# A change to a kernel

A Trainium2 kernel in Tile. Each change is traced through the code before it is run; then its result is given, and at the end why.

## The kernel

This version passes the check below. Parts that the changes do not touch are left out, as marked.

~~~python
import numpy as np
import concourse.bass as bass
import concourse.tile as tile
from concourse import mybir
from concourse.bass import ds
F32 = mybir.dt.float32
FR = mybir.dt.float32r
F16 = mybir.dt.float16
BF = mybir.dt.bfloat16
I32 = mybir.dt.int32
AF = mybir.ActivationFunctionType
ALU = mybir.AluOpType
AX = mybir.AxisListType
ET = mybir.EngineType
N = 6250
D = 256
NT = 49
NP = NT * 128
E = 200000
NG = 98
NGP = 104
NCP = NGP * 16
ROWC = 13
NSUB = 2 * NG
TROW = 264
TPAD = 6400
SENT = N
BIG = 1.0e30
WG = tuple(int(np.ceil(11.1 * (g + 1) / NG)) + 2 for g in range(NG))
WMAX = max(WG)
WIN = 113
AOFF = WIN - 1
ADUM = 6400
AROWS = ADUM + 256
COMB = ((74, 98), (50, 74), (23, 50), (10, 23), (0, 10))
NB = len(COMB)
PAIRS = tuple(((0,) if p == 24 else (47 - 2 * p, 48 - 2 * p)) for p in range(25))
MB = ((0, 10), (10, 18), (18, 23), (23, 24), (24, 25))
MBG = tuple(g0 for g0, _ in COMB)
MROW = tuple(128 * PAIRS[p1 - 1][0] for _, p1 in MB)
ROUND = ((0, 10), (10, 20), (20, 25))
RT = tuple(sum(len(PAIRS[p]) for p in range(*r)) for r in ROUND)
REG = tuple(128 * (t + 1) for t in RT)
NSLOT = tuple(t + 7 for t in RT)
XROW = 1282
HID = 1024
NEXP = 8
def rows_of(v):
    return np.ascontiguousarray(np.repeat(v.reshape((4, 4) + v.shape[1:]).swapaxes(0, 1).reshape(v.shape), 8, axis=0))
# ... lines 50 to 83 left out
COFF, CONSTS = host_consts()
# ... lines 85 to 172 left out
class Plan:
    LAT = dict(T=500, S=400, V=300, P=200, D=0)
    switch = 1300
    def __init__(self, kinds):
        self.free, self.jobs, self.events = {}, [], {}
        self.kinds = kinds
        self.slots = {n: 0 for names in kinds.values() for n in names}
        self.n, self.new, self.used, self.log = 0, [], {}, None
        self.table = "e"
        self.got = {k: names[0] for k, names in kinds.items()}
    def spawn(self, job, rank, at=0):
        self.n += 1
        self.jobs.append(dict(job=job, rank=(rank, self.n), base=at, top=at, want=None, dead=False))
# ... lines 186 to 276 left out
class K:
    def __init__(self, ctx, nc, tc, A, out):
        self.ctx, self.nc, self.tc, self.A, self.out = ctx, nc, tc, A, out
        ec = ctx.enter_context
        self.cst = ec(tc.tile_pool(name="cst", bufs=1))
        self.ps = ec(tc.tile_pool(name="ps", bufs=1, space=bass.MemoryType.PSUM))
        self.dr = ec(tc.tile_pool(name="dr", bufs=1, space=bass.MemoryType.DRAM))
        self.plan = Plan(dict(zh=["zh0", "zh1"], aT=["aT0", "aT1"], nu=["nu"], sm=["s0", "s1", "s2"], d=["s1", "s2"], tl=["tl0", "tl1", "tl2"]))
    def c(self, name):
        lo, hi = COFF[name]
        return self.cs[:, lo:hi]
    def bank(self, name):
        return self.ps.tile([128, 512], F32, name=self.plan.got[name], bufs=1)
    def split(self, src, hi, lo, n):
        yield "S", 90 + n
        self.nc.scalar.activation(hi, src, AF.Copy)
        yield "V", 70 + 1.05 * n
        self.nc.vector.tensor_tensor(lo, src, hi.bitcast(F32) if hi.dtype == FR else hi, op=ALU.subtract)
    def rstd(self, wk, out, var, n, name):
        nc = self.nc
        v = wk.tile([128, n], F32, name=name + "_v")
        y = wk.tile([128, n], F32, name=name + "_y")
        t = wk.tile([128, n], F32, name=name + "_t")
# ... lines 300 to 303 left out
        yield "S", 130
        nc.scalar.activation(y, y, AF.Exp, scale=-0.5)
        yield "V", 80
        nc.vector.tensor_tensor(t, y, y, op=ALU.mult)
# ... lines 308 to 311 left out
    def first(self, wk):
        nc, A, cst, dr = self.nc, self.A, self.cst, self.dr
        V, S = nc.vector, nc.scalar
        S.preload_act_table_set("natural_log_exp_and_others")
        self.cs = cst.tile([128, CONSTS.shape[1]], F32, name="cs")
        self.ones = cst.tile([128, 128], F32, name="ones")
        V.memset(self.ones, 1.0)
        self.rs = cst.tile([128, NT], F32, name="rs")
        self.nmr = cst.tile([128, NT], F32, name="nmr")
        self.tab = dr.tile([TPAD, TROW], F32, name="tab")
        self.xt = dr.tile([NT, 128, 512], F32, name="xt")
        self.acc = dr.tile([AROWS, 264], F32, name="acc")
        self.fp = dr.tile([NSUB, 264], F32, name="fp")
        self.at = dr.tile([NGP, 36, 512], F32, name="at")
        self.grec = dr.tile([128, NGP, 56], I32, name="grec")
        self.reld = dr.tile([NCP * 128], F16, name="reld")
        self.mrow = dr.tile([NCP, 386], BF, name="mrow")
        self.mrefd = dr.tile([128, NG + 1, 2], F32, name="mrefd")
        self.base = dr.tile([NP, D], F32, name="base")
        self.iow = cst.tile([128, WMAX, 2], F16, name="iow")
        self.rel2 = cst.tile([128, NSUB], F32, name="rel2")
        self.mref = cst.tile([128, NG + 1, 2], F32, name="mref")
        self.flag = cst.tile([1, 1], I32, name="flag")
        self.est = cst.tile([128, 4, D], FR, name="estk")
        self.ad = cst.tile([128, 2], F32, name="ad")
        self.invs = cst.tile([128, 1], F32, name="invs")
        self.on2 = cst.tile([96, 256], FR, name="on2")
        self.wdd = dr.tile([NEXP, 128, 4096], F16, name="wdd")
        self.reg = [dr.tile([NEXP * REG[r] + 128, XROW], F32, name=f"reg{r}") for r in range(len(ROUND))]
        self.jk = cst.tile([128, 256], F32, name="junk")
        self.sw, self.sh, self.yi = (cst.tile([128, 1], F32, name=k) for k in ("sw", "shd", "yi"))
    def p_weights(self, wk):
        nc, A = self.nc, self.A
        V, S, PE = nc.vector, nc.scalar, nc.tensor
        W = wk.tile([128, 2, D], F32, name="Wn", bufs=1)
        WT = wk.tile([128, 2, D], F32, name="WTn", bufs=1)
        acol = wk.tile([128, 2, 2], F32, name="acol", bufs=1)
# ... lines 349 to 353 left out
        sq = wk.tile([128, 512], F32, name="sq", bufs=1)
        ss = wk.tile([128, 2], F32, name="ss", bufs=1)
        Wf = W.rearrange("p a b -> p (a b)")
        yield "V", 600
        V.scalar_tensor_tensor(sq, Wf, 1.0, Wf, op0=ALU.mult, op1=ALU.mult, accum_out=ss[:, 0:1])
        yield "V", 80
        sq2 = wk.tile([128, 2], F32, name="sq2", bufs=1)
        V.scalar_tensor_tensor(sq2, acol[:, 0, :], 1.0, acol[:, 0, :], op0=ALU.mult, op1=ALU.mult, accum_out=ss[:, 1:2])
        ab = wk.tile([128, 2, 8], F32, name="ab", bufs=1)
# ... lines 363 to 366 left out
        t = wk.tile([128, 4], F32, name="p2t", bufs=1)
        b = wk.tile([128, 1], I32, name="p2b", bufs=1)
        sc = wk.tile([128, 1], F32, name="sc", bufs=1)
# ... lines 370 to 376 left out
        S.activation(t[:, 3:4], t[:, 2:3], AF.Ln)
        S.activation(t[:, 3:4], t[:, 3:4], AF.Exp, scale=0.5)
        for j in range(2):
            yield "V", 80
            V.tensor_scalar(ab[:, j, :], self.c("hm")[:, 8 * j:8 * j + 8], acol[:, 0, j:j + 1], None, op0=ALU.mult)
        yield "V", 300
        V.tensor_single_scalar(b, t[:, 3:4].bitcast(I32), 0x7F800000, op=ALU.bitwise_and)
        V.tensor_scalar(self.invs, b.bitcast(F32), 2.0 ** -14, None, op0=ALU.mult)
        V.reciprocal(sc, self.invs)
        we = wk.tile([128, 2, 264], F32, name="we", bufs=1)
        for m in range(2):
# ... lines 388 to 396 left out
        self.weh = wk.tile([128, 2, 264], FR, name="weh", bufs=1)
        self.wel = wk.tile([128, 2, 264], FR, name="wel", bufs=1)
        yield from self.split(we, self.weh, self.wel, 528)
        yield ("set", "we")
    def p_stats(self, wk):
        nc, V = self.nc, self.nc.vector
        for b in range(7):
            if b >= 3:
                yield ("ev", [("tab", t) for t in range(7 * b - 21, 7 * b - 14)])
            x = wk.tile([128, 7, D], F32, name="x7", bufs=3)
            yield "D", 600, "i"
            nc.sync.dma_start(x, self.A["x"][896 * b:896 * b + 896, :].rearrange("(k p) f -> p k f", p=128))
            yield ("set", ("x", b), 4000)
            self.plan.spawn(self.p_batch(wk, b, x), b)
    def p_batch(self, wk, b, x):
        V = self.nc.vector
        yield ("ev", ("x", b))
        st = wk.tile([128, 7, 2], F32, name="st", bufs=3)
        bs = wk.tile([128, 7, 6], F32, name="bs", bufs=3)
# ... lines 416 to 421 left out
        sl = slice(7 * b, 7 * b + 7)
# ... lines 423 to 427 left out
    def p_tile(self, wk, t, x):
        nc = self.nc
        V, S, PE = nc.vector, nc.scalar, nc.tensor
        yield ("get", "tl")
        xn = wk.tile([128, D], F32, name="xn", bufs=3)
        yield "S", 310
        S.activation(xn, x, AF.Identity, bias=self.nmr[:, t:t + 1], scale=self.rs[:, t:t + 1])
        yield ("get", "zh")
        pt = self.bank("zh")
# ... lines 437 to 439 left out
        xb = wk.tile([128, 2, 2, 128], FR, name="xb", bufs=3)
# ... lines 441 to 454 left out
        row = wk.tile([128, TROW], F32, name="row", bufs=3)
# ... lines 456 to 462 left out
    def p_encoder(self, wk):
        nc, A = self.nc, self.A
        V, S = nc.vector, nc.scalar
        est = wk.tile([128, D], F32, name="est", bufs=1)
        esa = wk.tile([128, D], F32, name="esa", bufs=1)
# ... lines 468 to 473 left out
        eh = wk.tile([128, D], FR, name="eh", bufs=1)
        el = wk.tile([128, D], F32, name="el", bufs=1)
        yield "V", 340
        V.tensor_tensor(est, est, esa, op=ALU.add)
# ... lines 478 to 485 left out
    def p_index(self, wk):
        nc, A = self.nc, self.A
        V, S, P = nc.vector, nc.scalar, nc.gpsimd
        dci = wk.tile([128, 6 * ROWC], I32, name="dci", bufs=1)
        cfs = wk.tile([128, NSUB], I32, name="cfs", bufs=1)
        sbr = wk.tile([128, NSUB], I32, name="sbr", bufs=1)
        pms = wk.tile([128, NSUB], F32, name="pms", bufs=1)
        wl = wk.tile([128, ROWC], F32, name="wl", bufs=1)
        nb, nm = NB - 1, len(MBG) - 1
        bi = wk.tile([1, 2 * nb + nm], I32, name="bi", bufs=1)
# ... lines 496 to 502 left out
        self.id16 = self.cst.tile([128, 128], F16, name="id16")
        yield "V", 100
        V.tensor_copy(self.id16, self.c("ident"))
        yield ("set", "ix", 4000)
        yield ("ev", "ix")
        yield "V", 900
        V.memset(self.mref, 0.0)
        V.tensor_copy(self.iow, self.c("iota")[:, 0:WMAX, None].to_broadcast([128, WMAX, 2]))
        V.tensor_tensor(self.rel2, sbr, cfs, op=ALU.subtract)
        V.tensor_tensor(self.rel2, self.rel2, pms, op=ALU.subtract)
        on2 = self.ones[0:96, 0:1].to_broadcast([96, 256])
        V.tensor_scalar(self.on2, on2, 1.0, None, op0=ALU.mult)
        z = wk.tile([128, 264], F32, name="z264", bufs=1)
# ... lines 516 to 519 left out
        dc = wk.tile([128, 6, ROWC], F32, name="dcf", bufs=1)
        tmp = wk.tile([128, 4, 2, ROWC], F32, name="tmpb", bufs=1)
# ... lines 522 to 532 left out
        bf = wk.tile([1, 2 * nb + nm], F32, name="bf", bufs=1)
# ... lines 534 to 540 left out
    def p_block(self, wk, t):
        nc, A = self.nc, self.A
        V, S, P = nc.vector, nc.scalar, nc.gpsimd
        bk = wk.tile([128, 528], I32, name="m_x", bufs=2)
        gr = wk.tile([128, 8, 56], I32, name="m_qp", bufs=2)
        ar = wk.tile([96, 512], F32, name="m_y", bufs=2)
# ... lines 547 to 558 left out
        rq = wk.tile([128, 128], F16, name="m_rq", bufs=1)
        mt = wk.tile([128, 386], BF, name="m_xn", bufs=1)
        yield "V", 200
        V.tensor_tensor(rq, di, dc(3), op=ALU.subtract)
# ... lines 563 to 567 left out
        eq = wk.tile([128, 2, 8, 16], F32, name="m_at", bufs=1)
# ... lines 569 to 572 left out
        V.tensor_tensor(eq, eq, self.c("side").rearrange("p (n c) -> p n c", n=2)[:, :, None, :].to_broadcast([128, 2, 8, 16]), op=ALU.mult)
        vm = gr[:, :, 32:48].bitcast(BF).rearrange("p g (n c) -> p n g c", n=2)
        yield "V", 200
        V.tensor_scalar(vm, eq, BIG, -BIG, op0=ALU.mult, op1=ALU.add)
# ... lines 577 to 590 left out
        ne = wk.tile([128, 128], F32, name="n_jk", bufs=1)
        yield "V", 200
        V.scalar_tensor_tensor(ne[:, 0:127], di[:, 1:128], 0.0, di[:, 0:127], op0=ALU.add, op1=ALU.is_lt, accum_out=self.bad[:, t:t + 1])
        hl = wk.tile([96, 2, 512], FR, name="m_xT", bufs=1)
# ... lines 595 to 601 left out
    def p_blocks(self, wk, ts):
# ... lines 603 to 606 left out
        if ts[-1] == 0:
            yield ("ev", [("pb", t) for t in range(ROWC)])
            V = self.nc.vector
# ... lines 610 to 619 left out
    def prologue(self, mx):
        self.dc = mx.tile([128, 6 * ROWC], I32, name="dc", bufs=1)
        self.bad = self.cst.tile([128, 20], F32, name="bad")
        with self.tc.tile_pool(name="su", bufs=2, side="right") as wk:
# ... lines 624 to 632 left out
    def edge_pools(self, wk, mx):
        self.wk = wk
        self.ld, self.gt, self.st, self.oh, self.gi = {}, {}, {}, {}, {}
        self.npair = 0
        self.at4 = [self.wk.tile([128, 512], FR, name=f"at4{k}", bufs=1) for k in range(2)]
        z = mx.tile([128, 264], F32, name="m_x1", bufs=1)
        self.nc.vector.memset(z, 0.0)
        self.nc.scalar.dma_start(self.acc.rearrange("(p a) f -> p a f", p=128), z[:, None, :].to_broadcast([128, AROWS // 128, 264]))
        for t in self.at4:
            self.nc.vector.tensor_scalar(t, self.ones[:, 0:1].to_broadcast([128, 512]), self.c("one2"), None, op0=ALU.mult)
    def e_loads(self):
        nc, wk = self.nc, self.wk
        t3 = self.tab.bitcast(F16).rearrange("n (s f) -> s n f", s=2)[:, :, 0:256]
        for i in range(NG):
# ... lines 647 to 653 left out
            rb = wk.tile([128, 2048], F16, name="rb", bufs=2)
            mk = wk.tile([128, 386], BF, name="mk", bufs=3)
            hw = wk.tile([128, 4, 256], F16, name="hw", bufs=2)
# ... lines 657 to 668 left out
    def e_index(self):
        for i in range(NG):
            g = NG - 1 - i
            yield ("ev", ("pb", g // 8))
            if i >= 6:
                yield ("ev", [("sx", i - 6), ("st", i - 6, 0), ("st", i - 6, 1)])
            gi = self.wk.tile([128, 56], I32, name="gi", bufs=6)
            yield "D", 600, "i"
            self.nc.sync.dma_start(gi, self.grec[:, g, :])
            self.gi[i] = gi
            yield ("set", ("gi", i), 2300)
    def e_gather(self):
        nc, wk = self.nc, self.wk
        for i in range(NG):
            yield ("ev", ("gi", i))
            for s in (1, 0):
# ... lines 685 to 687 left out
                G = wk.tile([128, 8, TROW], F32, name="G", bufs=6)
# ... lines 689 to 711 left out
    def e_done(self, i, n):
        yield ("ev", [("pr", k) for k in range(n - 7, n + 1)])
        yield ("set", ("sc", i))
    def e_pair(self, i, q, j, n):
        nc, wk = self.nc, self.wk
        V, S, PE = nc.vector, nc.scalar, nc.tensor
        at4, rb, mk, hw, _ = self.ld[i]
        if j == 0:
            oht = wk.tile([128, 512], F16, name="oht", bufs=2)
            self.oh[i, q] = oht
            yield "V", 263
            V.tensor_scalar(oht.rearrange("p (c e) -> p c e", c=4), rb.rearrange("p (c q e) -> p q c e", c=4, q=4)[:, q], self.c("p64"), None, op0=ALU.is_equal)
            yield ("set", ("oh", i, q))
        else:
            yield ("ev", ("oh", i, q))
            oht = self.oh.pop((i, q))
        at = self.st[i]
        hs = wk.tile([128, 512], F32, name="hs", bufs=2)
# ... lines 730 to 740 left out
        pr = wk.tile([128, 512], F32, name="pr", bufs=3)
# ... lines 742 to 749 left out
    def e_softmax(self, i, prs):
        nc, wk = self.nc, self.wk
        g = NG - 1 - i
        V, S, PE = nc.vector, nc.scalar, nc.tensor
        mk, gi = self.ld[i][2], self.ld[i][4]
        rc = gi[:, 16:32].bitcast(F16).rearrange("p (c z) -> p c z", z=2)
        vm = gi[:, 32:48].bitcast(BF)
        W = WG[g]
        if i >= 2:
            yield ("ev", [("ag", i - 2, 0), ("ag", i - 2, 1)])
        msk = wk.tile([128, 16, W, 2], F16, name="msk", bufs=2)
# ... lines 761 to 763 left out
        sp = wk.tile([128, 2, 4, 4, 8], F16, name="sp", bufs=1)
# ... lines 765 to 771 left out
        at = self.st.pop(i)
# ... lines 773 to 775 left out
        a1 = wk.tile([128, 128], F32, name="a1", bufs=1)
# ... lines 777 to 779 left out
        aT = wk.tile([128, 128], F32, name="a3")
        yield "V", 202
        V.scalar_tensor_tensor(aT, a1, 0.2, a1, op0=ALU.mult, op1=ALU.max)
        th = wk.tile([128, 2], F32, name="th")
        jk = wk.tile([128, 256], F32, name="jk", bufs=1)
# ... lines 785 to 787 left out
        tm = wk.tile([128, 2, 16], F32, name="tm")
# ... lines 789 to 794 left out
        cc = wk.tile([128, 2], F32, name="cc")
# ... lines 796 to 799 left out
        f = wk.tile([128, 128], F32, name="f")
        yield "V", 263
        V.tensor_tensor_scan(f, mk[:, 0:128], aT, cc[:, 0:1], op0=ALU.add, op1=ALU.max)
        m = wk.tile([128, 128], F32, name="m")
        yield "V", 263
        V.tensor_tensor_scan(m[:, 127::-1], mk[:, 128:0:-1], f[:, 127::-1], cc[:, 1:2], op0=ALU.add, op1=ALU.max)
        d = wk.tile([128, 128], F32, name="f")
        yield "V", 202
        V.tensor_tensor(d, aT, m, op=ALU.subtract)
        yield "S", 100, "i"
        S.activation(self.mref[:, g, :], m[:, 0:128:127], AF.Copy)
        ex = wk.tile([128, 128], F32, name="ex")
        yield "S", 293, "", "e"
        S.activation(ex, d, AF.Exp, scale=self.invs)
        yield ("get", "sm")
        xp = self.bank("sm")
        yield "T", 120
        PE.transpose(xp[:, 0:128], ex, self.c("ident"))
        eh = wk.tile([128, 128], F16, name="eh")
        el = wk.tile([128, 128], F16, name="el")
# ... lines 820 to 825 left out
        sh = wk.tile([128, 16, W, 8], F16, name="sh", bufs=1)
        sl = wk.tile([128, 16, W, 8], F16, name="sl", bufs=1)
# ... lines 828 to 835 left out
    def e_aggregate(self, i, s, msk, eh, el, sh, sl):
        nc, wk = self.nc, self.wk
        V, S, PE = nc.vector, nc.scalar, nc.tensor
# ... lines 839 to 841 left out
        G = self.gt[i, s].bitcast(F16)
        W = WG[g]
        KW = W * n
        ext = wk.tile([128, 2, 128], F32, name="ext")
        oh = wk.tile([128, 128], F32, name="oh")
        sq = wk.tile([128, 128], F32, name="sq", bufs=1)
        yield "S", 480, "i"
        S.activation(sq[:KW, :WIN], self.c("iota")[:KW, :WIN], AF.Square, bias=self.rel2[:KW, j:j + 1])
        S.activation(oh[:KW, :WIN], sq[:KW, :WIN], AF.Relu, bias=self.ones[:KW, 0:1], scale=-1.0)
        yield ("get", "sm")
        dn = self.bank("sm")
# ... lines 853 to 857 left out
        dS = wk.tile([8, 128], F32, name="dS")
# ... lines 859 to 861 left out
        for h in range(2):
            yield ("get", "nu")
            nu = self.ps.tile([128, 8, W, 4], F32, name="nu", bufs=1)
# ... lines 865 to 880 left out
        rw = wk.tile([128, 264], F32, name="rw")
# ... lines 882 to 886 left out
        yield "T", 455
        PE.matmul(pw[0:WIN, 0:264], oh[:KW, 0:WIN], rw[:KW], start=True, stop=True)
        ws = wk.tile([128, 264], F32, name="ws")
        yield "S", 275
# ... lines 891 to 900 left out
    def edges(self):
        pl = self.plan
        pl.spawn(self.e_index(), 0)
        pl.spawn(self.e_loads(), 0)
        pl.spawn(self.e_gather(), 0)
        pl.spawn(self.e_scores(), 0)
    def c_batch(self, wk, b):
        nc, A = self.nc, self.A
        V, S, PE, P = nc.vector, nc.scalar, nc.tensor, nc.gpsimd
# ... lines 910 to 915 left out
        ei = wk.tile([64, 4], I32, name="c_ei", bufs=1)
        er = wk.tile([64, 64], I32, name="c_er", bufs=1)
        TR = wk.tile([64, 264], F32, name="c_T", bufs=1)
        FR_ = wk.tile([64, 264], F32, name="c_F", bufs=1)
        rt = wk.tile([64, 2, 8], F32, name="c_rt", bufs=1)
# ... lines 921 to 932 left out
        ef = wk.tile([64, 4], F32, name="c_ef", bufs=1)
        u = wk.tile([64, 8], F32, name="c_u", bufs=1)
        ix = wk.tile([64, 2], I32, name="c_ix", bufs=1)
# ... lines 936 to 948 left out
        V.tensor_scalar(u[:nb, 5:6], u[:nb, 5:6], self.c("pcol")[:nb], None, op0=ALU.add)
        V.tensor_copy(ix[:nb], u[:nb, 4:6])
        yield "P", 1040
        P.indirect_dma_start(out=FR_[:nb], out_offset=None, in_=self.acc, in_offset=bass.IndirectOffsetOnAxis(ap=ix[:nb, 0:1], axis=0))
        yield ("set", ("cf", b), 2500)
        c8 = wk.tile([64, 8], F32, name="c_c8", bufs=1)
        dg = wk.tile([64, 8, 64], F32, name="c_dg", bufs=1)
        EQ = wk.tile([64, 64], F32, name="c_EQ", bufs=1)
        ea = wk.tile([64, 64], F32, name="c_ea", bufs=1)
# ... lines 958 to 968 left out
        M = wk.tile([64, 8], F32, name="c_M", bufs=1)
# ... lines 970 to 977 left out
        yield "S", 130, "", "e"
        S.activation(rt[:nb], rt[:nb], AF.Exp, scale=self.invs[:nb])
        yield "V", 80
        V.tensor_scalar(rt[:nb, 1, :], rt[:nb, 1, :], u[:nb, 0:1], None, op0=ALU.mult)
# ... lines 982 to 996 left out
        yield "P", 1040
        P.indirect_dma_start(out=self.acc, out_offset=bass.IndirectOffsetOnAxis(ap=ix[:nb, 1:2], axis=0), in_=ro[:nb], in_offset=None)
        yield ("set", ("cb", b), 2500)
    def m_weight(self, wk, src, hi, lo, n):
        stg = wk.tile([128, 2048], F32, name="big", bufs=1)
        yield "D", 600
        self.nc.sync.dma_start(stg[:, 0:n], src)
        yield ("set", ("mw", id(hi)), 3000)
        yield ("ev", ("mw", id(hi)))
        st = stg[:, 0:n]
        yield "S", 90 + 0.9 * n
        self.nc.scalar.activation(hi, st, AF.Copy)
        yield "V", 70 + 1.05 * n
        self.nc.vector.tensor_tensor(lo, st, hi.bitcast(F32), op=ALU.subtract)
    def m_prep(self, wk):
        nc, A, V, S, PE, P = self.nc, self.A, self.nc.vector, self.nc.scalar, self.nc.tensor, self.nc.gpsimd
        yield ("ev", "blocks")
        self.wb = wk.tile([128, 2, 2048], FR, name="m_wb", bufs=1)
# ... lines 1015 to 1018 left out
        br = wk.tile([128, 2048], F32, name="big", bufs=1)[0:96, 0:512]
        self.brow = wk.tile([96, 512], FR, name="m_brow", bufs=1)
# ... lines 1021 to 1029 left out
        V.tensor_tensor(br, br, self.brow.bitcast(F32), op=ALU.subtract)
        V.tensor_scalar(br, br, self.c("r1")[0:96], None, op0=ALU.mult)
        V.scalar_tensor_tensor(self.brow, self.brow.bitcast(F32), self.c("r0")[0:96], br, op0=ALU.mult, op1=ALU.add)
        self.kvacc = wk.tile([128, 2, 129], F32, name="m_x1", bufs=1)
        vt = wk.tile([128, 2, 2, 129], F32, name="m_y2", bufs=1)
# ... lines 1035 to 1045 left out
        self.kvm = wk.tile([128, 2, 132], F32, name="m_kvm", bufs=1)
# ... lines 1047 to 1051 left out
        wqo = wk.tile([128, 2, 2, 2, 256], FR, name="m_wqo", bufs=1)
# ... lines 1053 to 1058 left out
        self.w2 = wk.tile([128, 8, 256], F32, name="m_w2", bufs=1)
        self.b1 = wk.tile([128, 8], F32, name="m_b1", bufs=1)
        self.lnr = wk.tile([128, 4, 256], F32, name="m_lnr", bufs=1)
        lnc = wk.tile([128, 4], F32, name="m_lnc", bufs=1)
        stg = wk.tile([128, 2048], F32, name="big", bufs=1)
# ... lines 1064 to 1074 left out
        for j in range(2):
            sj = stg[:, 1024 * j:1024 * j + 1024]
            yield "S", 1100
            S.activation(self.w1[0][:, j], sj, AF.Copy, scale=lnc[:, j:j + 1])
            yield "V", 1200
            V.scalar_tensor_tensor(self.w1[1][:, j], sj, lnc[:, j:j + 1], self.w1[0][:, j].bitcast(F32), op0=ALU.mult, op1=ALU.subtract)
# ... lines 1081 to 1097 left out
    def m_a(self, wk, t):
        nc = self.nc
        V, S, PE = nc.vector, nc.scalar, nc.tensor
        xa = wk.tile([128, 2, 2, 128], FR, name="m_xb", bufs=2)
# ... lines 1102 to 1114 left out
        r = wk.tile([128, 256], F32, name="m_r", bufs=2)
        yield "S", 275
        S.activation(r, d[:, 0:256], AF.Relu, scale=-1.0)
        yield "S", 310, "", "e"
        S.activation(r, r, AF.Exp, scale=-1.0)
        kp = wk.tile([128, 256], F32, name="m_qp", bufs=2)
        yield "V", 335
# ... lines 1122 to 1128 left out
        K = min(128, N - 128 * t)
# ... lines 1130 to 1137 left out
    def norm(self, wk, y, sm, nt, bits=False):
        V, S = self.nc.vector, self.nc.scalar
        jk = self.jk
        q = wk.tile([128, 6, 2], F32, name="n_q", bufs=4)
# ... lines 1142 to 1149 left out
        if bits:
            i = lambda k: a(k).bitcast(I32)
            yield "V", 70
            V.tensor_single_scalar(i(2), i(1), 1, op=ALU.arith_shift_right)
            yield "V", 70
            V.tensor_scalar(i(2), i(2), -1.0, float(0x5F3759DF), op0=ALU.mult, op1=ALU.add)
        else:
            yield "S", 400, "", "e"
            S.activation(a(2), a(1), AF.Ln)
            S.activation(a(2), a(2), AF.Exp, scale=-0.5)
        for o in (2, 2, 4) if bits else (4,):
            yield "V", 70
# ... lines 1162 to 1167 left out
        V.tensor_tensor(a(5), a(4), a(0), op=ALU.mult)
        return q
    def m_loads(self, wk):
        for p in range(25):
# ... lines 1172 to 1174 left out
            xb = wk.tile([128, 2, 512], FR, name="m_xb", bufs=2)
# ... lines 1176 to 1179 left out
            x = wk.tile([128, 2, 256], F32, name="m_x", bufs=2)
# ... lines 1181 to 1184 left out
    def m_b(self, wk, p):
        nc = self.nc
        V, S, PE, P = nc.vector, nc.scalar, nc.tensor, nc.gpsimd
        nt, t0 = len(PAIRS[p]), PAIRS[p][0]
# ... lines 1189 to 1193 left out
        qp = wk.tile([128, 2, 256], F32, name="m_qp", bufs=2)
        for m in range(2):
# ... lines 1196 to 1204 left out
            r = wk.tile([128, 256], F32, name="m_r", bufs=2)
            yield "S", 275
            S.activation(r[:, 0:n], d[:, 0:n], AF.Relu, scale=-1.0)
            yield "S", 310, "", "e"
            S.activation(r[:, 0:n], r[:, 0:n], AF.Exp, scale=-1.0)
            yield "V", 335
            V.scalar_tensor_tensor(qp[:, m, 0:n], d[:, 0:n], 0.0, r[:, 0:n], op0=ALU.max, op1=ALU.add)
            yield ("put", "d")
        y = wk.tile([128, 2, 256], F32, name="m_y", bufs=2)
        sm = wk.tile([128, 2], F32, name="m_sm", bufs=4)
        for t in range(nt):
# ... lines 1216 to 1220 left out
            z = wk.tile([128, 2, 4], F32, name="m_z", bufs=2)
# ... lines 1222 to 1224 left out
            yield "V", 80
            V.reciprocal(z, z)
            at = wk.tile([128, 256], F32, name="m_at", bufs=1)
            yield "V", 340
# ... lines 1229 to 1235 left out
            aT = wk.tile([128, 2, 2, 128], FR, name="m_aT", bufs=1)
# ... lines 1237 to 1252 left out
        for t in range(nt):
            yield "S", 310
            S.activation(y[:, t], y[:, t], AF.Identity, bias=q[:, 5, t:t + 1], scale=q[:, 4, t:t + 1])
        if p >= 1:
            yield ("ev", ("w1", p - 1))
# ... lines 1258 to 1263 left out
        xT = wk.tile([128, 2, 2, 256], FR, name="m_xT", bufs=1)
# ... lines 1265 to 1269 left out
        x1 = wk.tile([128, 2, 256], F32, name="m_x1", bufs=1)
        yield "V", 70 + 265 * nt
        V.tensor_tensor(x1[:, 0:nt], y[:, 0:nt], g2(0), op=ALU.mult)
        hid = wk.tile([128, 8, 256], F32, name="big", bufs=1)
        def first(m):
            d = self.bank("d")
            yield "T", 670, "i"
            k = 0
            for j in range(2):
                for s, w in three:
                    PE.matmul(d[:, 0:n], self.w1[w][:, j, 128 * m:128 * m + 128], xT[:, s, j, 0:n], start=(k == 0), stop=(k == 5))
                    k += 1
            yield ("mark", m)
            return d
# ... lines 1284 to 1297 left out
        y = wk.tile([128, 2, 256], F32, name="m_y2", bufs=1)
        sm = wk.tile([128, 2], F32, name="m_sm", bufs=4)
        for t in range(nt):
# ... lines 1301 to 1306 left out
            yield "V", 340
            V.scalar_tensor_tensor(y[:, t], d[:, 0:256], 1.0, x1[:, t], op0=ALU.mult, op1=ALU.add, accum_out=sm[:, t:t + 1])
            yield ("put", "d")
        yield ("set", ("w2", p))
# ... lines 1311 to 1313 left out
        for t in range(nt):
            yield "S", 310
            S.activation(y[:, t], y[:, t], AF.Identity, bias=q[:, 5, t:t + 1], scale=q[:, 4, t:t + 1])
        yield "V", 70 + 265 * nt
        V.tensor_tensor(y[:, 0:nt], y[:, 0:nt], g2(1), op=ALU.mult)
# ... lines 1319 to 1323 left out
    def pow2(self, wk, s, sq, name):
        nc, V, S = self.nc, self.nc.vector, self.nc.scalar
        inv = wk.tile([128, 1], F32, name=name + "_i", bufs=1)
        t = wk.tile([128, 1], F32, name=name + "_t", bufs=1)
        b = wk.tile([128, 1], I32, name=name + "_b", bufs=1)
# ... lines 1329 to 1331 left out
        S.activation(t, t, AF.Ln)
        S.activation(t, t, AF.Exp, scale=0.5)
        yield "V", 300
        V.tensor_single_scalar(b, t.bitcast(I32), 0x7F800000, op=ALU.bitwise_and)
        V.tensor_scalar(inv, b.bitcast(F32), 2.0 ** -13, None, op0=ALU.mult)
        V.reciprocal(s, inv)
        return inv
    def x_weights(self, wk):
        nc, A = self.nc, self.A
        V, S, PE = nc.vector, nc.scalar, nc.tensor
        sq = wk.tile([128, 26], F32, name="x_sq", bufs=1)
        b = wk.tile([128, 16], F32, name="x_b", bufs=1)
        yield "D", 600
        nc.sync.dma_start(b[:, 0:8], A["fb1"])
        for e in range(9):
            stg = wk.tile([128, 2048], F32, name="m_w2", bufs=1)
            jk = wk.tile([128, 2048], F32, name="m_wqo", bufs=1)
# ... lines 1349 to 1352 left out
            for j in range(2):
                yield "S", 1050, "i"
                S.activation(jk[:, 0:1024], stg[:, 1024 * j:1024 * j + 1024], AF.Square, accum_out=sq[:, 2 * e + j:2 * e + j + 1], scale=1.0 if e < 8 else 32.0)
        yield "V", 100
        V.scalar_tensor_tensor(b[:, 8:16], b[:, 0:8], 2.0, b[:, 0:8], op0=ALU.mult, op1=ALU.mult, accum_out=sq[:, 18:19])
# ... lines 1358 to 1361 left out
        t = wk.tile([128, 2], F32, name="x_t", bufs=1)
# ... lines 1363 to 1369 left out
        V.tensor_tensor(self.yi, wi, hi, op=ALU.mult)
        for e in range(8):
            stg = wk.tile([128, 2048], F32, name="m_w2", bufs=1)
            h = wk.tile([128, 2, 2048], F16, name="m_wqo", bufs=1)
# ... lines 1374 to 1377 left out
            for j in range(2):
                sl = slice(1024 * j, 1024 * j + 1024)
                yield "S", 1050, "i"
                S.activation(h[:, 0, sl], stg[:, sl], AF.Copy, scale=self.sw)
                yield "V", 1200
                V.scalar_tensor_tensor(h[:, 1, sl], stg[:, sl], self.sw, h[:, 0, sl], op0=ALU.mult, op1=ALU.subtract)
            yield "D", 600
            nc.sync.dma_start(self.wdd[e], h.rearrange("p s f -> p (s f)"))
        zr = wk.tile([128, 2048], F32, name="m_w2", bufs=1)
        yield "V", 1400
        V.memset(zr[:, 0:XROW], 0.0)
        V.memset(zr[:, 1280:1281], 1.0e9)
        yield "D", 600
        for r in range(len(ROUND)):
            nc.sync.dma_start(self.reg[r][NEXP * REG[r]:NEXP * REG[r] + 128], zr[:, 0:XROW])
        yield ("set", "wd", 3000)
    def x_prep(self, close):
        nc, A = self.nc, self.A
        V, S, PE = nc.vector, nc.scalar, nc.tensor
# ... lines 1397 to 1399 left out
        pool = self.tc.tile_pool(name="xm", bufs=1, side="right")
        wk = pool.__enter__()
        fw = wk.tile([128, 2, 2048], FR, name="x_fw")
        stg = wk.tile([128, 2048], F32, name="x_H", bufs=2)
        self.fb1 = wk.tile([128, 8], F32, name="x_b1")
        self.fwg = wk.tile([128, 8, 32], F32, name="x_wg")
        self.fbg = wk.tile([128, 8], F32, name="x_bg")
        self.tok = wk.tile([128, NT], F32, name="x_tok")
# ... lines 1408 to 1412 left out
        nc.sync.dma_start(self.tok, A["tokid"])
        yield ("set", "xl", 3000)
        yield ("ev", "xl")
        for j in range(2):
            sj = slice(1024 * j, 1024 * j + 1024)
            yield "S", 1050, "i"
            S.activation(fw[:, 0, sj], stg[:, sj], AF.Copy)
            yield "V", 1150
            V.tensor_tensor(fw[:, 1, sj], stg[:, sj], fw[:, 0, sj].bitcast(F32), op=ALU.subtract)
        self.fw1 = [fw[:, s].rearrange("p (j f) -> p j f", j=2) for s in range(2)]
        self.triB = wk.tile([128, 128], BF, name="x_tri")
        self.onB = wk.tile([128, 128], BF, name="x_on")
        self.run = wk.tile([128, len(ROUND), 8], F32, name="x_run")
        yield "V", 360
        V.tensor_copy(self.triB, self.c("tri"))
        V.tensor_copy(self.onB, self.ones)
        V.memset(self.run, 0.0)
        yield ("set", "xp")
        for b, (p0, p1) in enumerate(MB):
            yield ("ev", ("cb", b))
            for p in range(p0, p1):
                yield ("ev", ("b", p))
                if p >= 3:
                    yield ("ev", ("x1", p - 3))
                yield ("spawn", self.x_first(wk, p), 2000 + p)
        yield ("ev", "xdone")
        pool.__exit__(None, None, None)
    def x_rounds(self, close):
        nc = self.nc
        yield ("ev", ["mixed", "wd"])
        close()
        pool = self.tc.tile_pool(name="xs", bufs=1)
        wk = pool.__enter__()
        self.wd = wk.tile([128, 8, 2, 8, 256], F16, name="s_wd")
        for e in range(8):
            yield "D", 600
            nc.sync.dma_start(self.wd[:, e].rearrange("p s m c -> p (s m c)"), self.wdd[e])
        yield ("set", "xw", 4000)
        yield ("ev", ["xp", "xw"])
        for r in range(len(ROUND)):
            yield from self.x_slots(wk, r)
        yield ("ev", [("xs", n) for n in range(sum(NSLOT))])
        yield ("set", "xdone")
        pool.__exit__(None, None, None)
    def x_first(self, wk, p):
        nc = self.nc
        V, S, PE, P = nc.vector, nc.scalar, nc.tensor, nc.gpsimd
        nt, t0 = len(PAIRS[p]), PAIRS[p][0]
        n = 128 * nt
        rd = next(r for r in range(len(ROUND)) if p < ROUND[r][1])
        run = self.run[:, rd]
        ac = wk.tile([128, 2, 264], F32, name="x_ac", bufs=3)
        bs = wk.tile([128, 2, 256], F32, name="x_bs", bufs=3)
        yield "D", 1200
        r0 = AOFF + 128 * t0
        nc.sync.dma_start(ac[:, 0:nt], self.acc[r0:r0 + n].rearrange("(t p) f -> p t f", p=128))
        nc.sync.dma_start(bs[:, 0:nt], self.base[128 * t0:128 * t0 + n].rearrange("(t p) f -> p t f", p=128))
        yield ("set", ("xa", p), 2500)
        yield ("ev", ("xa", p))
        r = wk.tile([128, 2, 8], F32, name="x_r", bufs=2)
        yield "V", 80
        V.tensor_scalar(r[:, 0:nt], ac[:, 0:nt, 256:264], 1e-10, None, op0=ALU.max)
        yield "V", 80
        V.reciprocal(r[:, 0:nt], r[:, 0:nt])
        yield "V", 80
        V.tensor_scalar(r[:, 0:nt], r[:, 0:nt], self.invs, None, op0=ALU.mult)
        yield "V", 70 + 265 * nt
        x2 = ac[:, :, 0:256]
        V.tensor_tensor(x2[:, 0:nt].rearrange("p t (h e) -> p t h e", h=8), x2[:, 0:nt].rearrange("p t (h e) -> p t h e", h=8), r[:, 0:nt, :, None].to_broadcast([128, nt, 8, 32]), op=ALU.mult)
        sm = wk.tile([128, 2], F32, name="x_sm", bufs=4)
        for t in range(nt):
            yield "V", 340
            V.scalar_tensor_tensor(x2[:, t], x2[:, t], 1.0, bs[:, t], op0=ALU.mult, op1=ALU.add, accum_out=sm[:, t:t + 1])
        nq = yield from self.norm(wk, x2, sm, nt, True)
        xn = bs
        for t in range(nt):
            yield "S", 310
            S.activation(xn[:, t], x2[:, t], AF.Identity, bias=nq[:, 5, t:t + 1], scale=nq[:, 4, t:t + 1])
        if p >= 2:
            yield ("ev", ("xT", p - 2))
        yield ("get", "d")
        d = self.bank("d")
        yield "T", 450
# ... lines 1496 to 1498 left out
        xT = wk.tile([128, 2, 2, 256], FR, name="x_xT", bufs=2)
        yield from self.split(d[:, 0:2 * n].rearrange("p (j c) -> p j c", j=2), xT[:, 0, :, 0:n], xT[:, 1, :, 0:n], 2 * n)
        yield ("put", "d")
        if p >= 2:
            yield ("ev", ("xh", p - 2))
        Hh = wk.tile([128, 2, 8, 128], F16, name="x_Hh", bufs=2)
        Hl = wk.tile([128, 2, 8, 128], F16, name="x_Hl", bufs=2)
        Hf = wk.tile([128, 2048], F32, name="x_H", bufs=2).rearrange("p (m c) -> p m c", m=8)
        def first(m):
            d = self.bank("d")
            yield "T", 670, "i"
            k = 0
            for j in range(2):
                for s, w in ((0, 0), (0, 1), (1, 0)):
                    PE.matmul(d[:, 0:n], self.fw1[w][:, j, 128 * m:128 * m + 128], xT[:, s, j, 0:n], start=(k == 0), stop=(k == 5))
                    k += 1
            yield ("mark", m)
            return d
        ahead = None
        for m in range(8):
            if ahead is None:
                yield ("get", "d")
                ahead = yield from first(m)
            d, ahead = ahead, None
            if m < 7 and (yield ("try", "d")):
                ahead = yield from first(m + 1)
            yield "S", 310, m, "g"
            S.activation(Hf[:, m, 0:n], d[:, 0:n], AF.Gelu, bias=self.fb1[:, m:m + 1])
            yield ("put", "d")
            if m % 4 == 3:
                u = m // 4
                hv = Hf[:, 4 * u:4 * u + 4, 0:n].rearrange("p m (t c) -> p t m c", t=nt)
                for t in range(nt):
                    yield "S", 90 + 460, "i"
                    S.activation(Hh[:, t, 4 * u:4 * u + 4], hv[:, t], AF.Copy, scale=self.sh)
                    yield "V", 610
                    V.scalar_tensor_tensor(Hl[:, t, 4 * u:4 * u + 4], hv[:, t], self.sh, Hh[:, t, 4 * u:4 * u + 4], op0=ALU.mult, op1=ALU.subtract)
        yield ("set", ("xT", p))
        if p >= 2:
            yield ("ev", ("x1", p - 2))
        yield ("get", "d")
        lg = self.bank("d")
        yield "T", 900
        for u in range(2):
            for v in range(4):
                PE.matmul(lg[32 * v:32 * v + 32, 0:n], self.fwg[:, 4 * u + v, :], Hf[:, 4 * u + v, 0:n], start=(u == 0), stop=(u == 1), tile_position=(0, 32 * v))
        XR = [wk.tile([128, XROW + 6], F32, name=f"x_XR{t}", bufs=2) for t in range(nt)]
        for t in range(nt):
            yield "S", 310, "i"
            S.activation(XR[t][:, 1024:1280], x2[:, t], AF.Copy)
            for s, H in ((0, Hh), (1, Hl)):
                yield "D", 600, "i"
                nc.sync.dma_start(XR[t][:, 512 * s:512 * s + 512].bitcast(F16).rearrange("p (m c) -> p m c", m=8), H[:, t].rearrange("p m c -> p (m c)"), transpose=True)
        yield ("set", ("xh", p))
        ls = wk.tile([128, 256], F32, name="x_ls", bufs=2)
        yield "S", 275
        S.activation(ls[:, 0:n], lg[:, 0:n], AF.Copy)
        yield ("put", "d")
        yield ("get", "d")
        d = self.bank("d")
        yield "T", 860
        for t in range(nt):
            PE.matmul(d[:, 8 * t:8 * t + 8], ls[:, 128 * t:128 * t + 128], self.c("sel8"), start=True, stop=True)
        q = wk.tile([128, 6, 2, 8], F32, name="x_q", bufs=2)
        w = wk.tile([128, 6, 2], F32, name="x_wt", bufs=2)
        b8 = lambda a: a[:, :, None].to_broadcast([128, nt, 8])
        sl = slice(0, nt)
        yield "V", 90
        V.tensor_tensor(q[:, 0, sl], d[:, 0:8 * nt].rearrange("p (t e) -> p t e", e=8), self.fbg[:, None, :].to_broadcast([128, nt, 8]), op=ALU.add)
        yield ("put", "d")
        yield "V", 90
        V.tensor_reduce(w[:, 0, sl], q[:, 0, sl], axis=AX.X, op=ALU.max)
        yield "V", 90
        V.tensor_tensor(q[:, 1, sl], q[:, 0, sl], b8(w[:, 0, sl]), op=ALU.subtract)
        yield "S", 130, "", "e"
        S.activation(q[:, 2, sl], q[:, 1, sl], AF.Exp)
        yield "V", 90, "i"
        V.tensor_scalar(q[:, 3, sl], q[:, 1, sl], 0.0, -8.0, op0=ALU.is_equal, op1=ALU.mult)
        yield "V", 90
        V.tensor_tensor(q[:, 3, sl], q[:, 3, sl], self.c("e8")[:, None, :].to_broadcast([128, nt, 8]), op=ALU.add)
        yield "V", 90
        V.tensor_reduce(w[:, 1, sl], q[:, 3, sl], axis=AX.X, op=ALU.min)
        yield "V", 90
        V.tensor_reduce(w[:, 2, sl], q[:, 2, sl], axis=AX.X, op=ALU.add)
        yield "V", 90
        V.tensor_scalar(w[:, 1, sl], w[:, 1, sl], 8.0, None, op0=ALU.add)
        yield "V", 90
        V.reciprocal(w[:, 5, sl], w[:, 2, sl])
        oh = wk.tile([128, 2, 8], BF, name="x_oh", bufs=2)
        yield "V", 90
        V.tensor_tensor(q[:, 4, sl], self.c("e8")[:, None, :].to_broadcast([128, nt, 8]), b8(w[:, 1, sl]), op=ALU.is_equal)
        last = 128 * (t0 + nt) > N
        if last:
            yield "V", 90
            V.tensor_scalar(w[:, 3, nt - 1:nt], self.tok[:, NT - 1:NT], float(N), None, op0=ALU.is_lt)
            yield "V", 90
            V.tensor_scalar(q[:, 4, nt - 1], q[:, 4, nt - 1], w[:, 3, nt - 1:nt], None, op0=ALU.mult)
        yield "V", 90
        V.tensor_copy(oh[:, sl], q[:, 4, sl])
        if p:
            yield ("ev", ("xr", p - 1))
        yield ("get", "d")
        d = self.bank("d")
        yield "T", 60
        of = oh[:, sl].rearrange("p t e -> p (t e)")
        PE.matmul(d[:, 0:8 * nt], self.triB, of, start=True, stop=True)
        PE.matmul(d[:, 16:16 + 8 * nt], self.onB, of, start=True, stop=True)
        dv = d[:, 0:32].rearrange("p (k t e) -> p k t e", k=2, t=2)
        for t in range(nt):
            yield "V", 90
            V.tensor_tensor(q[:, 5, t], dv[:, 0, t], run, op=ALU.add)
            yield "V", 90
            V.tensor_tensor(run, run, dv[:, 1, t], op=ALU.add)
        yield ("put", "d")
        yield ("set", ("xr", p))
        yield "V", 90
        V.tensor_tensor(q[:, 5, sl], q[:, 5, sl], q[:, 4, sl], op=ALU.mult)
        yield "V", 90
        V.tensor_reduce(w[:, 4, sl], q[:, 5, sl], axis=AX.X, op=ALU.add)
        yield "V", 90
        V.scalar_tensor_tensor(w[:, 4, sl], w[:, 1, sl], float(REG[rd]), w[:, 4, sl], op0=ALU.mult, op1=ALU.add)
        if last:
            yield "V", 90
            V.tensor_scalar(w[:, 3, nt - 1:nt], w[:, 3, nt - 1:nt], -1.0e6, 1.0e6, op0=ALU.mult, op1=ALU.add)
            yield "V", 90
            V.tensor_tensor(w[:, 4, nt - 1:nt], w[:, 4, nt - 1:nt], w[:, 3, nt - 1:nt], op=ALU.add)
        ix = wk.tile([128, 2], I32, name="x_ix", bufs=2)
        yield "V", 90
        V.tensor_copy(ix[:, sl], w[:, 4, sl])
        yield "V", 90
        V.tensor_copy(w[:, 3, sl], self.tok[:, t0:t0 + nt])
        for t in range(nt):
            yield "V", 70
            V.tensor_copy(XR[t][:, 1280:1282], w[:, 3::2, t])
        yield ("set", ("xi", p), 3000)
        yield ("ev", ("xi", p))
        for t in range(nt):
            yield "P", 1040
            P.indirect_dma_start(out=self.reg[rd], out_offset=bass.IndirectOffsetOnAxis(ap=ix[:, t:t + 1], axis=0), in_=XR[t][:, 0:XROW], in_offset=None,
                                 bounds_check=NEXP * REG[rd] - 1, oob_is_err=False)
        yield ("set", ("x1", p), 2500)
    def x_slots(self, wk, r):
        nc, A = self.nc, self.A
        V, S, PE = nc.vector, nc.scalar, nc.tensor
        f = wk.tile([128, 4, 8], F32, name="s_f")
        fi = wk.tile([128, 8], I32, name="s_fi")
        g = wk.tile([128, 2, 8], F32, name="s_g")
        h = wk.tile([128, 4], F32, name="s_h")
        pad = wk.tile([1, 8], I32, name="s_pad", bufs=2)
        st = wk.tile([1, 2, 128], I32, name="s_st", bufs=2)
        io = self.c("pcol")
        e8 = self.c("e8")
        run, reg, R = self.run[:, r], self.reg[r], REG[r]
        yield ("ev", [("x1", p) for p in range(*ROUND[r])])
        yield "V", 1700
        V.scalar_tensor_tensor(f[:, 0], e8, float(R), run, op0=ALU.mult, op1=ALU.add)
# ... lines 1655 to 1657 left out
        V.tensor_single_scalar(fi, fi, 7, op=ALU.arith_shift_right)
# ... lines 1659 to 1689 left out
    def x_slot(self, wk, r, k, n, st):
        nc, A = self.nc, self.A
        V, S, PE, P = nc.vector, nc.scalar, nc.tensor, nc.gpsimd
        reg, R = self.reg[r], REG[r]
        HT = wk.tile([128, 2, 8, 128], F16, name="s_HT", bufs=3)
        xr = wk.tile([128, 258], F32, name="s_xr", bufs=3)
        bd = wk.tile([128, 256], F32, name="s_bd", bufs=3)
# ... lines 1697 to 1717 left out
        ti = wk.tile([128, 1], I32, name="s_ti", bufs=3)
# ... lines 1719 to 1726 left out
    def comb_chain(self, wk):
        for b in range(NB):
            yield from self.c_batch(wk, b)
    def general(self, wk):
        nc, A, tc = self.nc, self.A, self.tc
        V, S, PE, P, sy = nc.vector, nc.scalar, nc.tensor, nc.gpsimd, nc.sync
        st = self.dr.tile([AROWS, 272], F32, name="gst")
        z = wk.tile([128, 272], F32, name="g_z", bufs=1)
# ... lines 1735 to 1737 left out
        wB = wk.tile([128, 5, 256], F32, name="g_w", bufs=1)
# ... lines 1739 to 1742 left out
        with tc.For_i(0, NCP, 1) as i:
            sr = wk.tile([128, 1], I32, name="g_sr", bufs=1)
            dc = wk.tile([128, 1], I32, name="g_dc", bufs=1)
            db = wk.tile([128, 128], I32, name="g_db", bufs=1)
            ea = wk.tile([128, 3], F32, name="g_ea", bufs=1)
# ... lines 1748 to 1751 left out
            gs = wk.tile([128, TROW], F32, name="g_gs", bufs=1)
            gd = wk.tile([128, TROW], F32, name="g_gd", bufs=1)
            so = wk.tile([128, 272], F32, name="g_so", bufs=1)
# ... lines 1755 to 1757 left out
            hs = wk.tile([128, 264], F32, name="g_hs", bufs=1)
            hd = wk.tile([128, 264], F32, name="g_hd", bufs=1)
# ... lines 1760 to 1762 left out
            en = wk.tile([128, 256], F32, name="g_en", bufs=1)
# ... lines 1764 to 1768 left out
            al = wk.tile([128, 8], F32, name="g_al", bufs=1)
# ... lines 1770 to 1772 left out
            EQ = wk.tile([128, 128], F32, name="g_EQ", bufs=1)
            eb = wk.tile([128, 128], F32, name="g_eb", bufs=1)
            df = wk.tile([128, 1], F32, name="g_df", bufs=1)
# ... lines 1776 to 1779 left out
            dg = wk.tile([128, 8, 128], F32, name="g_dg", bufs=1)
            V.tensor_tensor(dg, self.c("ident")[:, None, :].to_broadcast([128, 8, 128]), al[:, :, None].to_broadcast([128, 8, 128]), op=ALU.mult)
            M = wk.tile([128, 8], F32, name="g_M", bufs=1)
            tm = wk.tile([128, 4, 128], F32, name="g_tm", bufs=1)
# ... lines 1784 to 1789 left out
            rp = wk.tile([128, 2], F32, name="g_rp", bufs=1)
# ... lines 1791 to 1794 left out
            wi = wk.tile([128, 1], I32, name="g_wi", bufs=1)
            V.tensor_copy(wi, rp[:, 0:1])
            sn = wk.tile([128, 272], F32, name="g_sn", bufs=1)
            V.tensor_tensor(sn[:, 264:272], so[:, 264:272], M, op=ALU.max)
            ex = wk.tile([128, 2, 8], F32, name="g_ex", bufs=1)
            V.tensor_tensor(ex[:, 0], so[:, 264:272], sn[:, 264:272], op=ALU.subtract)
            V.tensor_tensor(ex[:, 1], al, sn[:, 264:272], op=ALU.subtract)
            S.activation(ex, ex, AF.Exp, scale=self.invs)
            b = lambda t, k: t[:, k, :, None].to_broadcast([128, 8, 32])
            h3 = lambda t: t[:, 0:256].rearrange("p (h e) -> p h e", h=8)
# ... lines 1805 to 1813 left out
    def fallback(self):
        nc, tc = self.nc, self.tc
        rv = nc.values_load(self.flag[0:1, 0:1], min_val=0, max_val=1 << 24, skip_runtime_bounds_check_because="a count of misplaced edges")
        with tc.If(rv > 0):
            with tc.tile_pool(name="gk", bufs=1) as wk:
# ... lines 1819 to 1826 left out
def body(nc, tc, A, out):
    from contextlib import ExitStack
    with ExitStack() as ctx:
        o = K(ctx, nc, tc, A, out)
        ctx.enter_context(tc.manual_schedule())
        with tc.tile_pool(name="cm", bufs=1) as cm:
            mix = tc.tile_pool(name="mx", bufs=1)
            mx = mix.__enter__()
            o.prologue(mx)
            edge = tc.tile_pool(name="wk", bufs=2, side="right")
# ... lines 1837 to 1846 left out
def kernel(**inputs):
    import concourse.bacc as bacc
    from concourse.bass_utils import run_bass_kernel_spmd
    nc = bacc.Bacc("TRN2", target_bir_lowering=False, num_devices=1)
    arrays = {"in_" + k: v for k, v in host_layout(inputs).items()}
    A = {k[3:]: nc.dram_tensor(k, v.shape, mybir.dt.from_np(v.dtype), kind="ExternalInput").ap() for k, v in arrays.items()}
    out = nc.dram_tensor("out", (N, D), F32, kind="ExternalOutput").ap()
    with tile.TileContext(nc) as tc:
        body(nc, tc, A, out)
    r = run_bass_kernel_spmd(nc, [arrays], core_ids=[0])
    return r.results[0]["out"]
~~~

## The check

Each version is built for the chip and then run in the instruction-level simulator with its race detector on. The run must end, and the outputs must be finite and agree with the reference within bounds. A version can fail by a data race, a semaphore race, a deadlock, NaN or inf, wrong values, a read of memory that it has not written, or a refusal by the build. The simulator fills memory that was never written with NaN and refuses most reads of bytes that still belong to an earlier tile. Tile gives a tile its slot at its first write; tiles of one tag take their slots in the order in which the code first writes them, while other ready work may be reordered; a deadlock over slots is found when the kernel is built. The race detector takes semaphore waits and drains, with what follows from them, as order. Queue order serves between TensorE's matmuls and transposes, except in the row-tile case below; on another engine it does not order a compute instruction's write after an earlier compute instruction's read, whatever the distance. It also counts as data races, when nothing orders them, two engines on one PSUM bank and 32-partition quadrant, reads included; two matmuls from different row tiles of one tiling mode into one bank and quadrant; and two Pool instructions in which different Q7 cores both read or both write the same 16 partitions, the cores being counted from each operand's start partition. A wait on an engine's compute instruction covers its earlier compute instructions. Most reads of SBUF or PSUM bytes last written under another tensor's name are refused, padding included.

## Change 1, to the kernel above

~~~diff
--- before.py
+++ after.py
@@ -1433,7 +1433,7 @@
             for p in range(p0, p1):
                 yield ("ev", ("b", p))
                 if p >= 3:
-                    yield ("ev", ("x1", p - 3))
+                    yield ("ev", ("xh", p - 3))
                 yield ("spawn", self.x_first(wk, p), 2000 + p)
         yield ("ev", "xdone")
         pool.__exit__(None, None, None)
@@ -1469,7 +1469,7 @@
         nc.sync.dma_start(bs[:, 0:nt], self.base[128 * t0:128 * t0 + n].rearrange("(t p) f -> p t f", p=128))
         yield ("set", ("xa", p), 2500)
         yield ("ev", ("xa", p))
-        r = wk.tile([128, 2, 8], F32, name="x_r", bufs=2)
+        r = wk.tile([128, 2, 8], F32, name="x_r", bufs=3)
         yield "V", 80
         V.tensor_scalar(r[:, 0:nt], ac[:, 0:nt, 256:264], 1e-10, None, op0=ALU.max)
         yield "V", 80
@@ -1534,15 +1534,15 @@
                     yield "V", 610
                     V.scalar_tensor_tensor(Hl[:, t, 4 * u:4 * u + 4], hv[:, t], self.sh, Hh[:, t, 4 * u:4 * u + 4], op0=ALU.mult, op1=ALU.subtract)
         yield ("set", ("xT", p))
-        if p >= 2:
-            yield ("ev", ("x1", p - 2))
+        if p >= 3:
+            yield ("ev", ("x1", p - 3))
         yield ("get", "d")
         lg = self.bank("d")
         yield "T", 900
         for u in range(2):
             for v in range(4):
                 PE.matmul(lg[32 * v:32 * v + 32, 0:n], self.fwg[:, 4 * u + v, :], Hf[:, 4 * u + v, 0:n], start=(u == 0), stop=(u == 1), tile_position=(0, 32 * v))
-        XR = [wk.tile([128, XROW + 6], F32, name=f"x_XR{t}", bufs=2) for t in range(nt)]
+        XR = [wk.tile([128, XROW + 6], F32, name=f"x_XR{t}", bufs=3) for t in range(nt)]
         for t in range(nt):
             yield "S", 310, "i"
             S.activation(XR[t][:, 1024:1280], x2[:, t], AF.Copy)
@@ -1559,8 +1559,8 @@
         yield "T", 860
         for t in range(nt):
             PE.matmul(d[:, 8 * t:8 * t + 8], ls[:, 128 * t:128 * t + 128], self.c("sel8"), start=True, stop=True)
-        q = wk.tile([128, 6, 2, 8], F32, name="x_q", bufs=2)
-        w = wk.tile([128, 6, 2], F32, name="x_wt", bufs=2)
+        q = wk.tile([128, 6, 2, 8], F32, name="x_q", bufs=4)
+        w = wk.tile([128, 6, 2], F32, name="x_wt", bufs=4)
         b8 = lambda a: a[:, :, None].to_broadcast([128, nt, 8])
         sl = slice(0, nt)
         yield "V", 90
@@ -1570,8 +1570,14 @@
         V.tensor_reduce(w[:, 0, sl], q[:, 0, sl], axis=AX.X, op=ALU.max)
         yield "V", 90
         V.tensor_tensor(q[:, 1, sl], q[:, 0, sl], b8(w[:, 0, sl]), op=ALU.subtract)
-        yield "S", 130, "", "e"
-        S.activation(q[:, 2, sl], q[:, 1, sl], AF.Exp)
+        yield "S", 130, "", "g"
+        S.activation(q[:, 2, sl], q[:, 1, sl], AF.Tanh, scale=0.5)
+        yield "V", 90
+        V.tensor_scalar(q[:, 4, sl], q[:, 2, sl], -1.0, 1.0, op0=ALU.mult, op1=ALU.add)
+        yield "V", 90
+        V.reciprocal(q[:, 4, sl], q[:, 4, sl])
+        yield "V", 90
+        V.scalar_tensor_tensor(q[:, 2, sl], q[:, 2, sl], 1.0, q[:, 4, sl], op0=ALU.add, op1=ALU.mult)
         yield "V", 90, "i"
         V.tensor_scalar(q[:, 3, sl], q[:, 1, sl], 0.0, -8.0, op0=ALU.is_equal, op1=ALU.mult)
         yield "V", 90
@@ -1584,7 +1590,7 @@
         V.tensor_scalar(w[:, 1, sl], w[:, 1, sl], 8.0, None, op0=ALU.add)
         yield "V", 90
         V.reciprocal(w[:, 5, sl], w[:, 2, sl])
-        oh = wk.tile([128, 2, 8], BF, name="x_oh", bufs=2)
+        oh = wk.tile([128, 2, 8], BF, name="x_oh", bufs=4)
         yield "V", 90
         V.tensor_tensor(q[:, 4, sl], self.c("e8")[:, None, :].to_broadcast([128, nt, 8]), b8(w[:, 1, sl]), op=ALU.is_equal)
         last = 128 * (t0 + nt) > N
@@ -1622,7 +1628,7 @@
             V.tensor_scalar(w[:, 3, nt - 1:nt], w[:, 3, nt - 1:nt], -1.0e6, 1.0e6, op0=ALU.mult, op1=ALU.add)
             yield "V", 90
             V.tensor_tensor(w[:, 4, nt - 1:nt], w[:, 4, nt - 1:nt], w[:, 3, nt - 1:nt], op=ALU.add)
-        ix = wk.tile([128, 2], I32, name="x_ix", bufs=2)
+        ix = wk.tile([128, 2], I32, name="x_ix", bufs=4)
         yield "V", 90
         V.tensor_copy(ix[:, sl], w[:, 4, sl])
         yield "V", 90
~~~

### Trace

1. Hunks in order.
 - x_prep: the spawn of `x_first(p)` now waits on `("xh", p - 3)` instead of `("x1", p - 3)`.
 - `x_r`: 2 to 3 slots of 64 B.
 - The wait before `lg`: from `("x1", p - 2)`, p>=2, to `("x1", p - 3)`, p>=3. `x_XR0` and `x_XR1`: 2 to 3 slots.
 - `x_q` and `x_wt`: 2 to 4 slots.
 - `AF.Exp` becomes `AF.Tanh` with scale 0.5 and table class "g", plus three Vector instructions using `q[:, 4]` as scratch.
 - `x_oh` and `x_ix`: 2 to 4 slots.

2. Spawn gate. For p=0,1,2 there is no wait. p=3 waits xh 0, p=12 waits xh 9, p=24 waits xh 21. Which tiles did x1 protect? `x_ac` has 3 slots, so p=3 takes the slot of p=0. The last use of `ac` is `S.activation(XR[t][:, 1024:1280], x2[:, t], AF.Copy)`, and `x2 = ac[:, :, 0:256]`. That copy is issued before `yield ("set", ("xh", p))`. All accessors of ac 0 are therefore traced before p=3 issues its load, and Tile makes the load wait for the copy. `x_bs` (as `xn`) is last read by the transposes feeding `xT`, earlier still. Both close on the position of the xh set.

3. Other tags before xh. `x_sm` and `n_q` have 4 slots and are consumed by the two `AF.Identity` activations; at most three jobs (p-2, p-1, p) lie before their xh, so 4 suffice. `x_r` now has 3 for the same three jobs. `x_xT` still has `("xT", p - 2)` before it. `Hh`, `Hl` and `x_H` still have `("xh", p - 2)`, and the last reads of H, by `lg` and the transposing DMAs, precede that set.

4. XR with three slots. p=3 takes the slot of p=0, whose last reader is the indirect DMA before `("set", ("x1", p), 2500)`. Job 3 passes `("x1", p - 3)` = x1 0 first. For p=12 it is x1 9. For p=24, nt=1, only `x_XR0` is made, and its slot is that of p=21, covered by x1 21. Each column 0 to 1281 is written before the scatter: 0-1023 by two transposing DMAs, 1024-1279 by the copy, 1280-1281 by the `w[:, 3::2, t]` copy. The width still matches.

5. Tags after xh. `x_q`, `x_wt`, `x_oh` and `x_ix` are first written past the x1 p-3 wait, so at most p-2, p-1 and p are live in them; 4 slots cover that. `w[:, 3::2, t]` reads rows 3 and 5, both written in the same job. The scatter reads `ix`, kept by its slot until x1.

6. `x_ls` keeps 2 slots, and its old guard x1 p-2 is gone. Question: can job p=2 write the third `ls` before job 0 has issued the matmul reading its own? Job 2 must first pass xh 0, then run eight rounds of `first(m)` and Gelu, then `lg`. After xh 0, job 0 has one ScalarE copy, `put`, `get d`, and the matmul. Job 0 carries rank 2000 against 2002, and job 2 gives up its `d` after each Gelu. If the order held the other way, a slot would be needed whose reader comes later, possibly a build deadlock. The scheduler that grants `d` is left out in `step`, so only rank and the eight intervening rounds speak for it. For p=12 against p=10 the picture is the same. No failure follows from the printed lines.

7. Event cycles. Job p at `("x1", p - 3)` holds no `d`: after m=7 `ahead` is None, and the `put` has run. Job p-3 needs only `("xr", p - 4)` and `d`, so it advances. At `("xr", p - 1)` no `d` is held either. The chain descends to p=0. x_prep itself only waits. No cycle.

8. Running counts. `run` is read and then updated in p order because of xr. The round changes at p=10 and 20 pick different slices, and x_slots waits for every x1 of its round. Earlier starts still pass `("cb", b)` and `("b", p)` in x_prep before `self.acc` and `self.base` are read. So the DRAM producers remain ahead.

9. Arithmetic. With x<=0 and t=tanh(x/2), exp(x)=(1+t)/(1-t). `q[:, 4]` = 1-t lies in [1,2], so the reciprocal is finite. Then `(q2 + 1.0) * q4` gives exp(x). At x=0, t=0 and the value is 1; at very negative x it is 0. The sum is at least 1. The cancellation in 1+t leaves an absolute error near 1e-7, harmless against a sum >=1. Expert selection uses `q[:, 1]` through `is_equal`, unaffected. Could the scratch in `q[:, 4]` leak? It is overwritten by the `is_equal` against `b8(w[:, 1, sl])` before its next read.

10. Operand legality. All three new instructions are SBUF to SBUF, fp32, equal shapes [128, nt, 8], start partition 0; `scalar_tensor_tensor` has both inputs in quadrant 0. Same-engine dependencies are tracked by Tile.

11. Table. Is Tanh in the Gelu set? The Trainium skill lists tanh with the exp and sigmoid sets and calls cheap functions filler, without listing the gelu set's members. It also says a compiler pass puts a load before each activation that needs one. The "g" tag only guides the plan's costs, so a miss would cost time, not values.

12. Space. Growth is 2*5152 = 10304 B for XR, plus 64+768+128+64+64: about 11.4 KB. The xm pool's printed tags come to roughly 107 KB: x_fw 16384, x_H 16384, ac and bs 12480, xT/Hh/Hl 24576, XR 30912, ls 2048, q 1536, and small ones. The mx pool lives beside it until `close()`. Its printed tags are roughly 85 KB, and cst and cm add more; the width of `cs` is left out. The total comes near the usable limit of about 208 KiB, but with lines missing in host_consts, m_prep, m_b and body it cannot be formed. A refusal stays possible, not shown.

13. Forecast. The riskiest new access is the earlier reload of `x_ac`, closed by the XR copy standing before the `xh` set. XR reuse is closed by `("x1", p - 3)`. What remains open is the space beside mx, then the slot order of `x_ls`; neither is driven to a failure by printed lines. The version is expected to pass.

Verdict before the run: it passes the check (chance of passing: 76 in 100).

### Result

The version passed the check.

## Why change 1 passed

A near version deadlocked:

~~~text
DeadlockException: Deadlock detected!
Tile x_q_49914 (needed by I-49921, InstTensorTensor from kernel.py::1567) is waiting for a slot of tag 'x_q' (without tag= or offset=, a tile's tag is its name) of pool 'xm' (bufs=2); all of that tag's slots are held by x_q_49751, x_q_49814.
If the tiles on a line above must be live at the same time, raise bufs= for their tag or give some of them another tag.
  line 1854, in kernel: with tile.TileContext(nc) as tc:
~~~

From that version to this one:

~~~diff
--- before.py
+++ after.py
@@ -1470,5 +1470,5 @@
         yield ("set", ("xa", p), 2500)
         yield ("ev", ("xa", p))
-        r = wk.tile([128, 2, 8], F32, name="x_r", bufs=2)
+        r = wk.tile([128, 2, 8], F32, name="x_r", bufs=3)
         yield "V", 80
         V.tensor_scalar(r[:, 0:nt], ac[:, 0:nt, 256:264], 1e-10, None, op0=ALU.max)
@@ -1560,6 +1560,6 @@
         for t in range(nt):
             PE.matmul(d[:, 8 * t:8 * t + 8], ls[:, 128 * t:128 * t + 128], self.c("sel8"), start=True, stop=True)
-        q = wk.tile([128, 6, 2, 8], F32, name="x_q", bufs=2)
-        w = wk.tile([128, 6, 2], F32, name="x_wt", bufs=2)
+        q = wk.tile([128, 6, 2, 8], F32, name="x_q", bufs=4)
+        w = wk.tile([128, 6, 2], F32, name="x_wt", bufs=4)
         b8 = lambda a: a[:, :, None].to_broadcast([128, nt, 8])
         sl = slice(0, nt)
@@ -1571,6 +1571,12 @@
         yield "V", 90
         V.tensor_tensor(q[:, 1, sl], q[:, 0, sl], b8(w[:, 0, sl]), op=ALU.subtract)
-        yield "S", 130, "", "e"
-        S.activation(q[:, 2, sl], q[:, 1, sl], AF.Exp)
+        yield "S", 130, "", "g"
+        S.activation(q[:, 2, sl], q[:, 1, sl], AF.Tanh, scale=0.5)
+        yield "V", 90
+        V.tensor_scalar(q[:, 4, sl], q[:, 2, sl], -1.0, 1.0, op0=ALU.mult, op1=ALU.add)
+        yield "V", 90
+        V.reciprocal(q[:, 4, sl], q[:, 4, sl])
+        yield "V", 90
+        V.scalar_tensor_tensor(q[:, 2, sl], q[:, 2, sl], 1.0, q[:, 4, sl], op0=ALU.add, op1=ALU.mult)
         yield "V", 90, "i"
         V.tensor_scalar(q[:, 3, sl], q[:, 1, sl], 0.0, -8.0, op0=ALU.is_equal, op1=ALU.mult)
@@ -1585,5 +1591,5 @@
         yield "V", 90
         V.reciprocal(w[:, 5, sl], w[:, 2, sl])
-        oh = wk.tile([128, 2, 8], BF, name="x_oh", bufs=2)
+        oh = wk.tile([128, 2, 8], BF, name="x_oh", bufs=4)
         yield "V", 90
         V.tensor_tensor(q[:, 4, sl], self.c("e8")[:, None, :].to_broadcast([128, nt, 8]), b8(w[:, 1, sl]), op=ALU.is_equal)
@@ -1623,5 +1629,5 @@
             yield "V", 90
             V.tensor_tensor(w[:, 4, nt - 1:nt], w[:, 4, nt - 1:nt], w[:, 3, nt - 1:nt], op=ALU.add)
-        ix = wk.tile([128, 2], I32, name="x_ix", bufs=2)
+        ix = wk.tile([128, 2], I32, name="x_ix", bufs=4)
         yield "V", 90
         V.tensor_copy(ix[:, sl], w[:, 4, sl])
~~~

The change lets `x_first` jobs overlap further: the spawn gate becomes `("xh", p - 3)` and the gate before `lg` becomes `("x1", p - 3)`. Job p can therefore write its `x_q` while jobs p-1 and p-2 have not yet issued their last reads of `q` and `w`, so three tiles of each tag can be live.

The easiest place to break was `q = wk.tile([128, 6, 2, 8], F32, name="x_q", bufs=2)`. The near version kept it, and the build stopped: a third `x_q` was needed by an `InstTensorTensor`, which fits the `V.tensor_tensor(q[:, 0, sl], ...)` write, while two earlier tiles held both slots. Their remaining readers come later in the traced order, likely behind the blocked write on the Vector queue, so neither slot could be freed.

Here `x_q`, `x_wt`, `x_oh` and `x_ix` have `bufs=4`. Because job p passes `("x1", p - 3)` before its first `x_q` write, at most p-2, p-1 and p are live, and four slots hold three. `x_XR0` and `x_XR1` have three slots under the same gate.

The replaced exponential is sound: (1+t)/(1-t) with t = tanh(x/2), x at most 0, keeps the divisor between 1 and 2.

On a chip. No chip run of this version is shown, and a pass in the simulator leaves that open.

The trace in hindsight. The forecast was right. Step 5 decided it: at most three live jobs against four slots, and the near version's message confirms that two are too few for `x_q`. Step 4 closes `x_XR` by the same gate.

Step 3 holds in "at most three jobs (p-2, p-1, p) lie before their xh": `x_prep` spawns the jobs in order and waits on each `("xh", p - 3)` in turn, so every job up to p-3 has set its xh when job p starts. Only its wording on `x_sm` is loose: the printed `AF.Identity` activations read `nq`, while `x_sm` goes into `norm`.

Step 6 rested on the left-out `step` and on rank; the pass settles that `x_ls` with two slots did not deadlock in this build. Step 12's sum could not be formed; the pass settles that it fits. Step 11's Gelu set membership rested on unlisted members.

To carry over. When a wait between overlapping jobs is moved back from p-2 to p-3, count the live jobs for every tag first written after it, and check that each tag's `bufs` covers them.
